# A change to a kernel

A Trainium2 kernel in raw Bass. Each change is traced through the code before it is run; then its result is given, and at the end why.

## The inputs

From the reference program:

~~~python
kernel_name = 'mk_xattn_ffn_d1_seqx_r4_1e96a1'
~~~

The reference program's inputs, by name, type and shape:

~~~text
x: float32 [4, 512, 256]
ctx_1024: float32 [4, 512, 256]
L0_xattn_Wq: float32 [256, 256]
L0_xattn_Wk: float32 [256, 256]
L0_xattn_Wv: float32 [256, 256]
L0_ffn_router_w: float32 [256, 64]
L0_ffn_router_b: float32 [64]
L0_ffn_w1: float32 [64, 256, 64]
L0_ffn_b1: float32 [64, 64]
L0_ffn_w2: float32 [64, 64, 256]
L0_ffn_b2: float32 [64, 256]
L0_ffn_sw1: float32 [2, 256, 512]
L0_ffn_sb1: float32 [2, 512]
L0_ffn_sw2: float32 [2, 512, 256]
L0_ffn_sb2: float32 [2, 256]
~~~

## The kernel

This version passes the check below. Parts that the changes do not touch are left out, as marked.

~~~python
from contextlib import ExitStack
import numpy as np
import concourse.bass as bass
from concourse import mybir
F32 = mybir.dt.float32
F32R = mybir.dt.float32r
ALU = mybir.AluOpType
ACT = mybir.ActivationFunctionType
AX_X = mybir.AxisListType.X
P = 128
GAMMA, THETA, SCALE_BASE, EPS = 0.96875, 10000.0, 512.0, 1e-5
TOP = 8
def build(nc, x, ctxT, wqkv, router_w, router_b, w_ffn, b1T, b2, sb2T, ident, table_q, table_k, decay, out):
    _, BT, D = x.shape
    B, _, KT, L = ctxT.shape
    E = router_w.shape[2]
    CHUNKS = w_ffn.shape[0]
    TURNS = CHUNKS // 2
    ROUTED = E // 2
    H = P // 2
    LT = L // P
    T = B * L
    HALF = T // 2
    BLK = 512
    NBLK = HALF // BLK
    HT = HALF // P
    assert 2 * E == P and D == 256 and KT == 2 and L == BLK and NBLK == 2 and BT == B * LT
    cw_dram = nc.dram_tensor("cw_by_expert", [E, T], F32, kind="Internal").ap()
    with ExitStack() as st:
        def sb(name, shape, dt=F32):
            return st.enter_context(nc.sbuf_tensor(name, shape, dt))
        def sem(name):
            return st.enter_context(nc.semaphore(name))
        ps = [st.enter_context(nc.psum_tensor(f"ps{i}", [P, 2, BLK], F32)) for i in range(4)]
        x_sb = sb("x_sb", [P, BT, D])
        xn_hi = sb("xn_hi", [P, KT, T], F32R)
        xn_lo = sb("xn_lo", [P, KT, T], F32R)
# ... lines 38 to 42 left out
        w_raw = sb("w_raw", [P, 3, KT, D])
        w_hi = sb("w_hi", [P, 3, KT, D], F32R)
        w_lo = sb("w_lo", [P, 3, KT, D], F32R)
        rw_raw = sb("rw_raw", [P, KT, E])
        rw_hi = sb("rw_hi", [P, KT, E], F32R)
        rw_lo = sb("rw_lo", [P, KT, E], F32R)
        rb_sb = sb("rb_sb", [P, E])
        xn = sb("xn", [P, LT, D])
        xn2 = sb("xn2", [P, LT, D])
# ... lines 52 to 55 left out
        outT = sb("outT", [P, KT, HALF])
# ... lines 57 to 60 left out
        SOFF = [sum(L - P * j for j in range(m)) for m in range(LT + 1)]
# ... lines 62 to 86 left out
        w1_raw = sb("w1_raw", [P, 2, KT, P])
        w2_raw = sb("w2_raw", [P, 2, D])
        w1_hi = sb("w1_hi", [P, 2, KT, P], F32R)
        w1_lo = sb("w1_lo", [P, 2, KT, P], F32R)
        w2_hi = sb("w2_hi", [P, 2, D], F32R)
        w2_lo = sb("w2_lo", [P, 2, D], F32R)
        b1_sb = sb("b1_sb", [P, NBLK, CHUNKS])
        sb2_sb = sb("sb2_sb", [P, 2, KT])
        sb2s = sb("sb2s", [P, KT])
# ... lines 96 to 98 left out
        s_ident, s_tabq, s_tabk, s_decay = sem("s_ident"), sem("s_tabq"), sem("s_tabk"), sem("s_decay")
        s_w = [sem(f"s_win{i}") for i in range(3)]
        s_rw, s_rb, s_small = sem("s_rw"), sem("s_rb"), sem("s_small")
        s_x = [sem(f"s_xin{b}") for b in range(B)]
        s_ctx = [sem(f"s_ctxin{b}") for b in range(B)]
        s_whi, s_wlo, s_rwhi, s_rwlo = sem("s_whi"), sem("s_wlo"), sem("s_rwhi"), sem("s_rwlo")
        s_mh, s_sb2s = sem("s_mh"), sem("s_sb2s")
        s_b2hi, s_b2hilo = sem("s_b2hi"), sem("s_b2hilo")
        s_st1, s_mv1, s_ve1, s_rs1, s_sm1, s_sh1, s_xn = (
            sem("s_st1"), sem("s_mv1"), sem("s_ve1"), sem("s_rs1"), sem("s_sm1"), sem("s_sh1"), sem("s_xn"))
# ... lines 109 to 111 left out
        s_rotq, s_rotk, s_q, s_k, s_v = sem("s_rotq"), sem("s_rotk"), sem("s_q"), sem("s_k"), sem("s_v")
# ... lines 113 to 122 left out
        s_w1in = [sem(f"s_w1in{i}") for i in range(2)]
        s_w2in = [sem(f"s_w2in{i}") for i in range(2)]
        s_cwb = [sem(f"s_cwbin{i}") for i in range(2)]
        s_w1hi, s_w1lo, s_w2hi, s_w2lo = sem("s_w1hi"), sem("s_w1lo"), sem("s_w2hi"), sem("s_w2lo")
        s_up, s_silu, s_hcw, s_hhi, s_hlo, s_down = (
            sem("s_up"), sem("s_silu"), sem("s_hcw"), sem("s_hhi"), sem("s_hlo"), sem("s_down"))
        s_outT, s_pout, s_y, s_store = sem("s_outT"), sem("s_pout"), sem("s_y"), sem("s_store")
        def f32(ap):
            return ap.bitcast(F32)
        def three(pe, dst, l_hi, l_lo, r_hi, r_lo, first, last):
            pe.matmul(dst, l_hi, r_lo, start=first, stop=False)
            pe.matmul(dst, l_lo, r_hi, start=False, stop=False)
            return pe.matmul(dst, l_hi, r_hi, start=False, stop=last)
        def score_ps(m):
            n = L - m * P
            return ps[0][:, m, 0:n] if m < 2 else ps[1][:, 0, (m - 2) * 2 * P:(m - 2) * 2 * P + n]
        def over_chunks(eng, half, step):
            step(half, 0, True, False)
            with eng.Fori(1, ROUTED // 2) as i:
                step(half, i, False, False)
            with eng.Fori(ROUTED // 2, TURNS - 1) as i:
                step(half, i, False, True)
            step(half, TURNS - 1, False, True)
        block = st.enter_context(nc.Block())
        @block.sync
        def _(sp):
            def load_x(b):
                sp.dma_start(x_sb[:, b * LT:(b + 1) * LT, :], x[:, b * LT:(b + 1) * LT, :]).then_inc(s_x[b], 16)
            def load_w(i):
                sp.dma_start(w_raw[:, i], wqkv[:, i]).then_inc(s_w[i], 16)
            load_w(1)
            sp.dma_start(cT[:, 0], ctxT[0]).then_inc(s_ctx[0], 16)
            load_x(0)
            load_w(2)
            sp.dma_start(id_sb[:], ident).then_inc(s_ident, 16)
            sp.dma_start(tabk_sb[:], table_k).then_inc(s_tabk, 16)
            load_w(0)
            sp.dma_start(tabq_sb[:], table_q).then_inc(s_tabq, 16)
            load_x(1)
            sp.dma_start(cT[:, 1], ctxT[1]).then_inc(s_ctx[1], 16)
            sp.dma_start(decay_sb[:], decay).then_inc(s_decay, 16)
            sp.dma_start(rw_raw[:], router_w).then_inc(s_rw, 16)
            sp.dma_start(rb_sb[:], router_b.partition_broadcast(P)).then_inc(s_rb, 16)
            for i in range(NBLK):
                sp.dma_start(b1_sb[:, i], b1T).then_inc(s_small, 16)
            sp.dma_start(sb2_sb[:], sb2T).then_inc(s_small, 16)
            for i in range(2):
                sp.dma_start(b2_raw[i * E:(i + 1) * E, :], b2).then_inc(s_small, 16)
            for b in range(2, B):
                load_x(b)
                sp.wait_ge(s_cTlo, b - 1)
                sp.dma_start(cT[:, b % 2], ctxT[b]).then_inc(s_ctx[b], 16)
            def load_w1(c, slot):
                sp.dma_start(w1_raw[:, slot], w_ffn[bass.ds(c, 1), :, 0:KT * P]
                             .rearrange("o p (k h) -> p (o k) h", k=KT)).then_inc(s_w1in[slot], 16)
            def step(half, i, first, shared):
                for slot in range(2):
                    c = i * 2 + slot
                    g = c + half * CHUNKS
                    ahead = (c + 1) % CHUNKS if isinstance(c, int) else c + 1
                    if not (half and isinstance(c, int) and c == CHUNKS - 1):
                        if not (half == 0 and first and slot == 0):
                            sp.wait_ge(s_w1lo, g)
                        load_w1(ahead, 1 - slot)
                    if not (first and half == 0):
                        sp.wait_ge(s_w2lo, g - 1)
                    sp.dma_start(w2_raw[:, slot], w_ffn[bass.ds(c, 1), :, KT * P:]
                                 .rearrange("o p n -> p (o n)")).then_inc(s_w2in[slot], 16)
                    if shared:
                        continue
                    if first and slot == 0:
                        for b in range(half * NBLK, (half + 1) * NBLK):
                            sp.wait_ge(s_cwout[b], 16)
                        if half == 0:
                            sp.wait_ge(s_k, B)
                    if not (first and half == 0):
                        sp.wait_ge(s_hcw, NBLK * (c + half * ROUTED - 1))
                    for e in range(2):
                        sp.dma_start(cwb[e * H:(e + 1) * H, slot, :],
                                     cw_dram[bass.ds(c * 2 + e, 1), half * HALF:(half + 1) * HALF]
                                     .broadcast_to([H, HALF])).then_inc(s_cwb[slot], 16)
            load_w1(0, 0)
            for half in range(2):
                over_chunks(sp, half, step)
        @block.tensor
        def _(pe):
            def transpose_x(b, dst):
                pe.wait_ge(s_xn, b + 1)
                for k in range(KT):
                    for t in range(LT):
                        last = pe.transpose(dst[:, k, t * P:(t + 1) * P], xn[:, t, k * P:(k + 1) * P], id_sb[:])
                last.then_inc(s_pxT, 1)
            def project(which, dst, src_hi, src_lo, done):
                for par in range(2):
                    for k in range(KT):
                        cols = slice(par * P, (par + 1) * P)
                        last = three(pe, dst[:, par, :], w_hi[:, which, k, cols], w_lo[:, which, k, cols],
                                     src_hi[:, k, :], src_lo[:, k, :], k == 0, k == KT - 1)
                last.then_inc(done, 1)
            def project_q(b):
                pe.wait_ge(s_xTlo, b + 1)
                if b >= 1:
                    pe.wait_ge(s_sc, 2 * b - 1)
                project(0, ps[0], xT_hi, xT_lo, s_pq)
            def project_k(b):
                pe.wait_ge(s_cTlo, b + 1)
                if b >= 1:
                    pe.wait_ge(s_sc, 2 * b)
                if b >= 3:
                    pe.wait_ge(s_cwlo, b - 2)
                project(1, ps[1], cT_hi, cT_lo, s_pk)
            def project_v(b):
                if b >= 1:
                    pe.wait_ge(s_x2, b)
                for t in range(LT):
                    for k in range(KT):
                        rows = slice(t * P, (t + 1) * P)
                        last = three(pe, ps[3][:, t // 2, (t % 2) * D:(t % 2 + 1) * D], cT_hi[:, k, rows],
                                     cT_lo[:, k, rows], w_hi[:, 2, k, :], w_lo[:, 2, k, :], k == 0, k == KT - 1)
                last.then_inc(s_pv, 1)
            def scores(b, pair):
                for m in (2 * pair, 2 * pair + 1):
                    for par in range(2):
                        last = pe.matmul(score_ps(m), k_[:, par, m * P:(m + 1) * P], q[:, par, m * P:L],
                                         start=par == 0, stop=par == 1)
                last.then_inc(s_ps, 1)
# ... lines 249 to 257 left out
            def transpose_x2(b):
                pe.wait_ge(s_xn2, b + 1)
                if b >= 1:
                    pe.wait_ge(s_lg, b)
                for k in range(KT):
                    for t in range(LT):
                        last = pe.transpose(ps[2][:, k, t * P:(t + 1) * P], xn2[:, t, k * P:(k + 1) * P], id_sb[:])
                last.then_inc(s_px2T, 1)
            def logits(b):
                pe.wait_ge(s_x2Tlo, b + 1)
                if b == 0:
                    pe.wait_ge(s_rwlo, 1)
                for t in range(LT):
                    rows = slice(b * L + t * P, b * L + (t + 1) * P)
                    for k in range(KT):
                        last = three(pe, ps[2][:, 0, t * E:(t + 1) * E], xn_hi[:, k, rows], xn_lo[:, k, rows],
                                     rw_hi[:, k, :], rw_lo[:, k, :], k == 0, k == KT - 1)
                last.then_inc(s_plg, 1)
            def transpose_cw(b, dst):
                pe.wait_ge(s_cw, b + 1)
                for t in range(LT):
                    last = pe.transpose(dst[:, t * P:(t + 1) * P], cw[:, t], id_sb[:])
                last.then_inc(s_pcw, 1)
            pe.wait_ge(s_wlo, 1)
            project_k(0)
            pe.wait_ge(s_wlo, 2)
            project_v(0)
            pe.wait_ge(s_ident, 16)
            transpose_x(0, ps[2])
            pe.wait_ge(s_wlo, 3)
            project_q(0)
            pe.wait_ge(s_rotq, 1)
            transpose_x(1, ps[0])
            for b in range(B):
                pe.wait_ge(s_q, b + 1)
                pe.wait_ge(s_k, b + 1)
                pe.wait_ge(s_xTlo, min(b + 2, B))
                scores(b, 0)
                scores(b, 1)
                if b >= 2:
                    transpose_cw(b - 2, ps[1][:, 1, :])
# ... lines 299 to 306 left out
                if b + 1 < B:
                    project_v(b + 1)
                if b + 2 < B:
                    pe.wait_ge(s_rotq, b + 2)
                    transpose_x(b + 2, ps[0])
            def up(half, slot):
                for n in range(NBLK):
                    cols = slice(half * HALF + n * BLK, half * HALF + (n + 1) * BLK)
                    for k in range(KT):
                        last = three(pe, ps[slot][:, n, :], w1_hi[:, slot, k, :], w1_lo[:, slot, k, :],
                                     xn_hi[:, k, cols], xn_lo[:, k, cols], k == 0, k == KT - 1)
                    last.then_inc(s_up, 1)
            def down(slot, g, end):
                pe.wait_ge(s_w2lo, g + 1)
                for n in range(NBLK):
                    pe.wait_ge(s_hlo, NBLK * g + n + 1)
                    for k in range(KT):
                        cols = slice(k * P, (k + 1) * P)
                        last = three(pe, ps[2 + k][:, n, :], w2_hi[:, slot, cols], w2_lo[:, slot, cols],
                                     h_hi[:, slot, n, :], h_lo[:, slot, n, :], False, end)
                last.then_inc(s_down, 1)
            def step(half, i, first, shared):
                for slot in range(2):
                    c = i * 2 + slot
                    g = c + half * CHUNKS
                    pe.wait_ge(s_w1lo, g + 1)
                    if first:
                        if half:
                            pe.wait_ge(s_y, slot + 1)
                    else:
                        pe.wait_ge(s_silu, NBLK * (g - 1))
                    up(half, slot)
                    if first and slot == 0:
                        if half == 0:
                            transpose_x2(B - 1)
                            pe.wait_ge(s_x2, B)
                            transpose_cw(B - 2, ps[3][:, 0, :])
                        continue
                    if first:
                        if half:
                            pe.wait_ge(s_outT, KT)
                        else:
                            logits(B - 1)
                            pe.wait_ge(s_lg, B)
                            pe.wait_ge(s_cwlo, B - 1)
                            pe.wait_ge(s_b2hilo, 2)
                        for k in range(KT):
                            for n in range(NBLK):
                                rows = slice(half * HALF + n * BLK, half * HALF + (n + 1) * BLK)
                                dst, cols = ps[2 + k][:, n, :], slice(k * P, (k + 1) * P)
                                pe.matmul(dst, b2_hilo[:, cols], cw_hi[:, rows], start=True, stop=False)
                                pe.matmul(dst, b2_hilo[0:E, cols], cw_lo[:, rows], start=False, stop=False)
                    down(1 - slot, g - 1, False)
                    if first and half == 0:
                        pe.wait_ge(s_silu, NBLK)
                        transpose_cw(B - 1, ps[0][:, 0, :])
                        pe.wait_ge(s_cwlo, B)
            for half in range(2):
                over_chunks(pe, half, step)
                down(1, (half + 1) * CHUNKS - 1, True)
                pe.wait_ge(s_silu, NBLK * (half + 1) * CHUNKS)
                pe.wait_ge(s_outT, (half + 1) * KT)
                for piece in range(2):
                    for t in range(HT // 2):
                        for k in range(KT):
                            at = (piece * HT // 2 + t) * P
                            last = pe.transpose(ps[piece][:, t // 2, (t % 2) * D + k * P:(t % 2) * D + (k + 1) * P],
                                                outT[:, k, at:at + P], id_sb[:])
                    last.then_inc(s_pout, 1)
        @block.scalar
        def _(act):
            def w_split(i):
                act.wait_ge(s_w[i], 16)
                act.copy(w_hi[:, i], w_raw[:, i]).then_inc(s_whi, 1)
            def ctx_hi(b):
                act.wait_ge(s_ctx[b], 16)
                if b >= 1:
                    act.wait_ge(s_pv, b)
                act.copy(cT_hi[:], cT[:, b % 2]).then_inc(s_cThi, 1)
            def x_hi(b, src):
                act.wait_ge(s_pxT, b + 1)
                if b >= 1:
                    act.wait_ge(s_pq, b)
                act.copy(xT_hi[:], src[:]).then_inc(s_xThi, 1)
            def normalise(b, which, dst, s_shift, s_used, s_done):
                act.wait_ge(s_shift, b + 1)
                if b >= 1:
                    act.wait_ge(s_used, b)
                for t in range(LT):
                    last = act.activation(dst[:, t, :], x_sb[:, b * LT + t, :], ACT.Identity,
                                          bias=shift[:, which, t:t + 1], scale=rstd[:, which, t:t + 1])
                last.then_inc(s_done, 1)
            def v_copy(b):
                act.wait_ge(s_pv, b + 1)
                if b >= 1:
                    act.wait_ge(s_po, b)
                act.copy(v[:], ps[3][:].rearrange("p a (t d) -> p (a t) d", d=D)).then_inc(s_v, 1)
            def x2_hi(b):
                act.wait_ge(s_px2T, b + 1)
                act.copy(xn_hi[:, :, b * L:(b + 1) * L], ps[2][:]).then_inc(s_x2Thi, 1)
            def exps(b):
                act.wait_ge(s_lsh, b + 1)
                if b >= 1:
                    act.wait_ge(s_sel, b)
                act.activation(ex[:], lsh[:], ACT.Exp).then_inc(s_ex, 1)
            def cw_copy(b, src):
                act.wait_ge(s_pcw, b + 1)
                if b >= 1:
                    act.wait_ge(s_cwout[b - 1], 16)
                act.copy(cwT[:], src[0:E, :]).then_inc(s_cwT, 1)
                act.copy(cw_hi[:, b * L:(b + 1) * L], src).then_inc(s_cwhi, 1)
            w_split(1)
            ctx_hi(0)
            w_split(2)
            normalise(0, 0, xn, s_sh1, s_pxT, s_xn)
            w_split(0)
            v_copy(0)
            x_hi(0, ps[2])
            normalise(1, 0, xn, s_sh1, s_pxT, s_xn)
            ctx_hi(1)
            x_hi(1, ps[0])
            act.wait_ge(s_rw, 16)
            act.copy(rw_hi[:], rw_raw[:]).then_inc(s_rwhi, 1)
            act.wait_ge(s_small, 80)
            act.copy(b2_hi[:], b2_raw[:]).then_inc(s_b2hi, 1)
            act.copy(b2_hilo[0:E], b2_raw[0:E]).then_inc(s_b2hilo, 1)
            for b in range(B):
                if b + 2 < B:
# ... lines 435 to 440 left out
                if b + 1 < B:
                    v_copy(b + 1)
                if b + 2 < B:
                    x_hi(b + 2, ps[0])
                    ctx_hi(b + 2)
                normalise(b, 1, xn2, s_sh2, s_px2T, s_xn2)
            def w1_split(slot, load):
                act.wait_ge(s_w1in[slot], load * 16)
                act.copy(w1_hi[:, slot], w1_raw[:, slot]).then_inc(s_w1hi, 1)
            def w2_split(slot, load):
                act.wait_ge(s_w2in[slot], load * 16)
                act.copy(w2_hi[:, slot], w2_raw[:, slot]).then_inc(s_w2hi, 1)
            def step(half, i, first, shared):
                for slot in range(2):
                    c = i * 2 + slot
                    g = c + half * CHUNKS
                    turn = i + half * TURNS
                    end = half and isinstance(c, int) and i == TURNS - 1
                    for n in range(NBLK):
                        act.wait_ge(s_up, NBLK * g + n + 1)
                        if first and half == 0:
                            act.wait_ge(s_ps, 2 * B)
                        else:
                            act.wait_ge(s_hlo, NBLK * (g - 2) + n + 1)
                        act.activation(h[:, slot, n], ps[slot][:, n, :], ACT.Silu,
                                       bias=b1_sb[:, n, bass.ds(c, 1)]).then_inc(s_silu, 1)
                    if not end:
                        w1_split(slot, turn + 2)
                    if first and half == 0 and slot == 0:
                        x2_hi(B - 1)
                        cw_copy(B - 2, ps[3][:, 0, :])
                    for n in range(NBLK):
                        if shared:
                            act.wait_ge(s_silu, NBLK * g + n + 1)
                        else:
                            act.wait_ge(s_hcw, NBLK * (c + half * ROUTED) + n + 1)
                        if not (first and half == 0):
                            act.wait_ge(s_down, g - 1)
                        act.copy(h_hi[:, slot, n], h[:, slot, n]).then_inc(s_hhi, 1)
                    if first and half == 0 and slot:
                        exps(B - 1)
                    if not (end and slot):
                        if not (first and half == 0 and slot == 0):
                            act.wait_ge(s_down, g)
                        w2_split(1 - slot, turn + 1 + slot)
                    if first and half == 0 and slot:
                        cw_copy(B - 1, ps[0][:, 0, :])
                        act.preload_act_table(ACT.Silu)
            w1_split(0, 1)
            w1_split(1, 1)
            w2_split(0, 1)
            for half in range(2):
                over_chunks(act, half, step)
                act.wait_ge(s_down, (half + 1) * CHUNKS)
                act.wait_ge(s_sb2s, 1)
                if half:
                    act.wait_ge(s_pout, 2)
                for k in range(KT):
                    act.activation(outT[:, k, :], ps[2 + k][:].rearrange("p a n -> p (a n)"), ACT.Identity,
                                   bias=sb2s[:, k:k + 1]).then_inc(s_outT, 1)
        @block.vector
        def _(dve):
            def stats_of(b, which, s_st, s_mv, s_shift):
                if b >= 1:
                    dve.wait_ge(s_shift, b)
                for t in range(LT):
                    dve.bn_stats(stats[:, which, t, :], x_sb[:, b * LT + t, :]).then_inc(s_st, 1)
                dve.wait_ge(s_st, LT * (b + 1))
                for t in range(LT):
                    dve.bn_aggr(mv[:, which, t, :], stats[:, which, t, :]).then_inc(s_mv, 1)
            def w_rest(i, count):
                dve.wait_ge(s_whi, count)
                dve.tensor_tensor(w_lo[:, i], w_raw[:, i], f32(w_hi[:, i]), ALU.subtract).then_inc(s_wlo, 1)
            def x_lo(b, src):
                dve.wait_ge(s_xThi, b + 1)
                dve.tensor_tensor(xT_lo[:], src[:], f32(xT_hi[:]), ALU.subtract).then_inc(s_xTlo, 1)
            def rotate(b, src, table, rot, s_src, s_used, s_done):
                dve.wait_ge(s_src, b + 1)
                if b >= 1:
                    dve.wait_ge(s_used, b)
                for par in range(2):
                    last = dve.tensor_tensor(rot[par], src[:, par:par + 1, :].broadcast_to([P, 2, L]), table[:],
                                             ALU.mult)
                last.then_inc(s_done, 1)
            def decayed(b, pair):
# ... lines 526 to 530 left out
                last.then_inc(s_sc, 1)
            def x2_lo(b):
                dve.wait_ge(s_x2Thi, b + 1)
                cols = slice(b * L, (b + 1) * L)
                dve.tensor_tensor(xn_lo[:, :, cols], ps[2][:], f32(xn_hi[:, :, cols]), ALU.subtract).then_inc(s_x2Tlo, 1)
            def route_1(b):
                dve.wait_ge(s_plg, b + 1)
                dve.tensor_tensor(lg[:], ps[2][:, 0, 0:LT * E].rearrange("p (t e) -> p t e", e=E),
                                  rb_sb[:].unsqueeze(1).broadcast_to([P, LT, E]), ALU.add).then_inc(s_lg, 1)
                dve.wait_ge(s_lg, b + 1)
                dve.tensor_reduce(lmax[:], lg[:], AX_X, ALU.max).then_inc(s_lmax, 1)
                dve.wait_ge(s_lmax, b + 1)
                dve.tensor_tensor(lsh[:], lg[:], lmax[:].unsqueeze(2).broadcast_to([P, LT, E]),
                                  ALU.subtract).then_inc(s_lsh, 1)
            def route_2(b):
                dve.wait_ge(s_ex, b + 1)
                for t in range(LT):
                    dve.max(top[:, t, :], ex[:, t, :]).then_inc(s_top, 1)
                dve.wait_ge(s_top, LT * (b + 1))
                for t in range(LT):
                    dve.match_replace(rest[:, t, :], top[:, t, :], ex[:, t, :], 0.0).then_inc(s_rest, 1)
                dve.tensor_reduce(tsum[:], top[:], AX_X, ALU.add).then_inc(s_tsum, 1)
                dve.wait_ge(s_rest, LT * (b + 1))
                dve.tensor_tensor(sel[:], ex[:], rest[:], ALU.subtract).then_inc(s_sel, 1)
                dve.wait_ge(s_tsum, b + 1)
                dve.reciprocal(rsum[:], tsum[:]).then_inc(s_rsum, 1)
                dve.wait_ge(s_sel, b + 1)
                dve.wait_ge(s_rsum, b + 1)
                if b >= 1:
                    dve.wait_ge(s_pcw, b)
                for i in range(2):
                    last = dve.tensor_tensor(cw[:, :, i * E:(i + 1) * E], sel[:],
                                             rsum[:].unsqueeze(2).broadcast_to([P, LT, E]), ALU.mult)
                last.then_inc(s_cw, 1)
            def cw_rest(b, src):
                dve.wait_ge(s_cwhi, b + 1)
                cols = slice(b * L, (b + 1) * L)
                dve.tensor_tensor(cw_lo[:, cols], src[0:E, :], f32(cw_hi[0:E, cols]), ALU.subtract).then_inc(s_cwlo, 1)
            def attended(b):
                dve.wait_ge(s_po, b + 1)
                rows = x_sb[:, b * LT:(b + 1) * LT, :]
                dve.tensor_tensor(rows, ps[3][:].rearrange("p a (t d) -> p (a t) d", d=D), rows, ALU.add).then_inc(s_x2, 1)
            def attended_stats(b):
                dve.wait_ge(s_x2, b + 1)
                stats_of(b, 1, s_st2, s_mv2, s_sh2)
            def combine_q(b):
                dve.wait_ge(s_rotq, b + 1)
                if b >= 1:
                    dve.wait_ge(s_ps, 2 * b)
                dve.tensor_tensor(q[:, 0, :], rot_q[0][:, 0, :], rot_q[1][:, 1, :], ALU.subtract)
                dve.tensor_tensor(q[:, 1, :], rot_q[0][:, 1, :], rot_q[1][:, 0, :], ALU.add).then_inc(s_q, 1)
            w_rest(1, 1)
            dve.wait_ge(s_cThi, 1)
            dve.tensor_tensor(cT_lo[:], cT[:, 0], f32(cT_hi[:]), ALU.subtract).then_inc(s_cTlo, 1)
            dve.wait_ge(s_x[0], 16)
            stats_of(0, 0, s_st1, s_mv1, s_sh1)
# ... lines 587 to 593 left out
            dve.wait_ge(s_tabq, 16)
            rotate(0, ps[0], tabq_sb, rot_q, s_pq, s_q, s_rotq)
            combine_q(0)
            x_lo(1, ps[0])
            dve.wait_ge(s_rwhi, 1)
            dve.tensor_tensor(rw_lo[:], rw_raw[:], f32(rw_hi[:]), ALU.subtract).then_inc(s_rwlo, 1)
            dve.wait_ge(s_small, 80)
            dve.tensor_tensor(sb2s[:], sb2_sb[:, 0, :], sb2_sb[:, 1, :], ALU.add).then_inc(s_sb2s, 1)
            dve.wait_ge(s_b2hi, 1)
            dve.tensor_tensor(b2_hilo[E:2 * E], b2_raw[E:2 * E], f32(b2_hi[E:2 * E]), ALU.subtract).then_inc(s_b2hilo, 1)
            dve.wait_ge(s_decay, 16)
            dve.wait_ge(s_rb, 16)
            for b in range(B):
# ... lines 607 to 621 left out
                    route_1(b - 1)
                attended_stats(b)
                if b + 2 < B:
                    x_lo(b + 2, ps[0])
                if b >= 1:
                    route_2(b - 1)
            def w1_rest(slot, count):
                dve.wait_ge(s_w1hi, count)
                dve.tensor_tensor(w1_lo[:, slot], w1_raw[:, slot], f32(w1_hi[:, slot]), ALU.subtract).then_inc(s_w1lo, 1)
            def w2_rest(slot, count):
                dve.wait_ge(s_w2hi, count)
                dve.tensor_tensor(w2_lo[:, slot], w2_raw[:, slot], f32(w2_hi[:, slot]), ALU.subtract).then_inc(s_w2lo, 1)
            def step(half, i, first, shared):
                for slot in range(2):
                    c = i * 2 + slot
                    g = c + half * CHUNKS
                    end = half and isinstance(c, int) and i == TURNS - 1
                    if not shared:
                        turn = i + half * (ROUTED // 2)
                        dve.wait_ge(s_cwb[slot], turn * 32 + 32)
                        for n in range(NBLK):
                            dve.wait_ge(s_silu, NBLK * g + n + 1)
                            dve.tensor_tensor(h[:, slot, n], h[:, slot, n], cwb[:, slot, n * BLK:(n + 1) * BLK],
                                              ALU.mult).then_inc(s_hcw, 1)
                    if not end:
                        w1_rest(slot, g + 3)
                    if first and half == 0 and slot == 0:
                        x2_lo(B - 1)
                        cw_rest(B - 2, ps[3][:, 0, :])
                    for n in range(NBLK):
                        dve.wait_ge(s_hhi, NBLK * g + n + 1)
                        dve.tensor_tensor(h_lo[:, slot, n], h[:, slot, n], f32(h_hi[:, slot, n]),
                                          ALU.subtract).then_inc(s_hlo, 1)
                    if first and half == 0 and slot:
                        route_1(B - 1)
                    if not (end and slot):
                        w2_rest(1 - slot, g + 2)
                    if first and half == 0 and slot:
                        route_2(B - 1)
                        cw_rest(B - 1, ps[0][:, 0, :])
            w1_rest(0, 1)
            w1_rest(1, 2)
            w2_rest(0, 1)
            for half in range(2):
                over_chunks(dve, half, step)
                for piece in range(2):
                    dve.wait_ge(s_pout, 2 * half + piece + 1)
                    at = half * HT + piece * HT // 2
                    rows = x_sb[:, at:at + HT // 2, :]
                    dve.tensor_tensor(rows, ps[piece][:].rearrange("p a (t d) -> p (a t) d", d=D), rows,
                                      ALU.add).then_inc(s_y, 1)
        @block.gpsimd
        def _(pool):
            pool.memset(minus_half[:], -0.5).then_inc(s_mh, 1)
            pool.wait_ge(s_mh, 1)
            def scale_shift(b, which, s_mv, s_used, s_ve, s_rs, s_sm, s_shift):
                pool.wait_ge(s_mv, LT * (b + 1))
                if b >= 1:
                    pool.wait_ge(s_used, b)
                pool.tensor_scalar(veps[:, which, :], mv[:, which, :, 1], EPS, None, ALU.add).then_inc(s_ve, 1)
                pool.wait_ge(s_ve, b + 1)
                pool.tensor_tensor(rstd[:, which, :], veps[:, which, :], minus_half[:], ALU.pow).then_inc(s_rs, 1)
                pool.wait_ge(s_rs, b + 1)
                pool.tensor_tensor(scaled_mean[:, which, :], mv[:, which, :, 0], rstd[:, which, :], ALU.mult).then_inc(s_sm, 1)
                pool.wait_ge(s_sm, b + 1)
                pool.tensor_scalar(shift[:, which, :], scaled_mean[:, which, :], -1.0, None, ALU.mult).then_inc(s_shift, 1)
            def combine_k(b):
                pool.wait_ge(s_rotk, b + 1)
                if b >= 1:
                    pool.wait_ge(s_ps, 2 * b)
                pool.tensor_tensor(k_[:, 0, :], rot_k[0][:, 0, :], rot_k[1][:, 1, :], ALU.subtract)
                pool.tensor_tensor(k_[:, 1, :], rot_k[0][:, 1, :], rot_k[1][:, 0, :], ALU.add).then_inc(s_k, 1)
            def ctx_lo(b):
                pool.wait_ge(s_cThi, b + 1)
                pool.tensor_tensor(cT_lo[:], cT[:, b % 2], f32(cT_hi[:]), ALU.subtract).then_inc(s_cTlo, 1)
            def cw_store(b):
                pool.wait_ge(s_cwT, b + 1)
                pool.dma_start(cw_dram[:, b * L:(b + 1) * L], cwT[:]).then_inc(s_cwout[b], 16)
            rows_1 = (0, s_mv1, s_xn, s_ve1, s_rs1, s_sm1, s_sh1)
            rows_2 = (1, s_mv2, s_xn2, s_ve2, s_rs2, s_sm2, s_sh2)
            scale_shift(0, *rows_1)
            scale_shift(1, *rows_1)
            combine_k(0)
            ctx_lo(1)
            for b in range(B):
                if b + 2 < B:
                    scale_shift(b + 2, *rows_1)
                if b >= 2:
                    cw_store(b - 2)
                if b + 1 < B:
                    combine_k(b + 1)
                scale_shift(b, *rows_2)
                if b + 2 < B:
                    ctx_lo(b + 2)
            cw_store(B - 2)
            cw_store(B - 1)
            for n in range(4):
                pool.wait_ge(s_y, n + 1)
                rows = slice(n * HT // 2, (n + 1) * HT // 2)
                pool.dma_start(out[:, rows], x_sb[:, rows]).then_inc(s_store, 16)
            pool.wait_ge(s_store, 4 * 16)
def shape_constants(L, D):
    f = np.float32
    half = D // 2
    scale_vec = (np.arange(0, D, 2, dtype=f) + f(0.4 * D)) / f(1.4 * D)
    pos = np.arange(L, dtype=f)
    scale = scale_vec[None, :] ** (pos / f(SCALE_BASE))[:, None]
    freqs = f(1.0) / f(THETA) ** (np.arange(half, dtype=f) / f(half))
    angle = pos[:, None] * freqs[None, :]
    sin, cos = np.sin(angle), np.cos(angle)
    inverse = f(1.0) / scale
    rot_q = np.stack([(cos * scale).T, (sin * scale).T], axis=1)
    rot_k = np.stack([(cos * inverse).T, (sin * inverse).T], axis=1)
    diff = np.arange(L, dtype=f)[None, :] - np.arange(P, dtype=f)[:, None]
    decay = np.where(diff >= 0, f(GAMMA) ** np.maximum(diff, 0), f(0.0))
    return {"rot_q": rot_q.astype(f), "rot_k": rot_k.astype(f), "decay": decay.astype(f),
            "ident": np.eye(P, dtype=f)}
def laid_out(inputs):
    a = {k: np.asarray(v) for k, v in inputs.items()}
    x, ctx = a["x"], a["ctx_1024"]
    B, L, D = x.shape
    KT, LT = D // P, L // P
    E, _, H = a["L0_ffn_w1"].shape
    ES, _, HS = a["L0_ffn_sw1"].shape
    PAIR, CS = P // H, HS // P
    def rows_by_kt(w):
        return w.reshape(KT, P, w.shape[1]).transpose(1, 0, 2)
    def even_odd(w):
        return np.concatenate([w[:, 0::2], w[:, 1::2]], axis=1)
# ... lines 751 to 767 left out
_NAMES = ["x", "ctxT", "wqkv", "router_w", "router_b", "w_ffn", "b1T", "b2", "sb2T",
          "ident", "rot_q", "rot_k", "decay"]
def kernel(**inputs):
    import concourse.bacc as bacc
    from concourse.bass_utils import run_bass_kernel_spmd
    B, L, D = inputs["x"].shape
# ... lines 774 to 777 left out
    for name in _NAMES:
        a = np.ascontiguousarray(laid[name])
        arrays[f"in_{name}"] = a
        args.append(nc.dram_tensor(f"in_{name}", a.shape, mybir.dt.from_np(a.dtype), kind="ExternalInput").ap())
    out = nc.dram_tensor("out_rows", (P, B * L // P, D), F32, kind="ExternalOutput").ap()
# ... lines 783 to 786 left out
~~~

## The check

Each version is built for the chip and then run in the instruction-level simulator with its race detector on. The run must end, and the outputs must be finite and agree with the reference within bounds. A version can fail by a data race, a semaphore race, a deadlock, NaN or inf, wrong values, a read of memory that it has not written, or a refusal by the build. The simulator fills memory that was never written with NaN and refuses most reads of bytes that still belong to an earlier tile.

## Change 1, to the kernel above

~~~diff
--- before.py
+++ after.py
@@ -43,9 +43,7 @@
         w_raw = sb("w_raw", [P, 3, KT, D])
         w_hi = sb("w_hi", [P, 3, KT, D], F32R)
         w_lo = sb("w_lo", [P, 3, KT, D], F32R)
-        rw_raw = sb("rw_raw", [P, KT, E])
-        rw_hi = sb("rw_hi", [P, KT, E], F32R)
-        rw_lo = sb("rw_lo", [P, KT, E], F32R)
+        rw_sb = sb("rw_sb", [P, KT, E])
         rb_sb = sb("rb_sb", [P, E])
         xn = sb("xn", [P, LT, D])
         xn2 = sb("xn2", [P, LT, D])
@@ -101,7 +99,7 @@
         s_rw, s_rb, s_small = sem("s_rw"), sem("s_rb"), sem("s_small")
         s_x = [sem(f"s_xin{b}") for b in range(B)]
         s_ctx = [sem(f"s_ctxin{b}") for b in range(B)]
-        s_whi, s_wlo, s_rwhi, s_rwlo = sem("s_whi"), sem("s_wlo"), sem("s_rwhi"), sem("s_rwlo")
+        s_whi, s_wlo = sem("s_whi"), sem("s_wlo")
         s_mh, s_sb2s = sem("s_mh"), sem("s_sb2s")
         s_b2hi, s_b2hilo = sem("s_b2hi"), sem("s_b2hilo")
         s_st1, s_mv1, s_ve1, s_rs1, s_sm1, s_sh1, s_xn = (
@@ -126,7 +124,9 @@
         s_w1hi, s_w1lo, s_w2hi, s_w2lo = sem("s_w1hi"), sem("s_w1lo"), sem("s_w2hi"), sem("s_w2lo")
         s_up, s_silu, s_hcw, s_hhi, s_hlo, s_down = (
             sem("s_up"), sem("s_silu"), sem("s_hcw"), sem("s_hhi"), sem("s_hlo"), sem("s_down"))
-        s_outT, s_pout, s_y, s_store = sem("s_outT"), sem("s_pout"), sem("s_y"), sem("s_store")
+        s_sums, s_pout, s_y = sem("s_sums"), sem("s_pout"), sem("s_y")
+        s_store = [sem(f"s_store{half}") for half in range(2)]
+        s_outT = [sem(f"s_outT{k}") for k in range(KT)]
         def f32(ap):
             return ap.bitcast(F32)
         def three(pe, dst, l_hi, l_lo, r_hi, r_lo, first, last):
@@ -156,12 +156,12 @@
             load_w(2)
             sp.dma_start(id_sb[:], ident).then_inc(s_ident, 16)
             sp.dma_start(tabk_sb[:], table_k).then_inc(s_tabk, 16)
+            load_x(1)
             load_w(0)
             sp.dma_start(tabq_sb[:], table_q).then_inc(s_tabq, 16)
-            load_x(1)
             sp.dma_start(cT[:, 1], ctxT[1]).then_inc(s_ctx[1], 16)
             sp.dma_start(decay_sb[:], decay).then_inc(s_decay, 16)
-            sp.dma_start(rw_raw[:], router_w).then_inc(s_rw, 16)
+            sp.dma_start(rw_sb[:], router_w).then_inc(s_rw, 16)
             sp.dma_start(rb_sb[:], router_b.partition_broadcast(P)).then_inc(s_rb, 16)
             for i in range(NBLK):
                 sp.dma_start(b1_sb[:, i], b1T).then_inc(s_small, 16)
@@ -204,6 +204,11 @@
             load_w1(0, 0)
             for half in range(2):
                 over_chunks(sp, half, step)
+            for n in range(NBLK, 2 * NBLK):
+                sp.wait_ge(s_y, n + 1)
+                rows = slice(n * LT, (n + 1) * LT)
+                sp.dma_start(out[:, rows], x_sb[:, rows]).then_inc(s_store[1], 16)
+            sp.wait_ge(s_store[1], 16 * NBLK)
         @block.tensor
         def _(pe):
             def transpose_x(b, dst):
@@ -266,12 +271,13 @@
             def logits(b):
                 pe.wait_ge(s_x2Tlo, b + 1)
                 if b == 0:
-                    pe.wait_ge(s_rwlo, 1)
+                    pe.wait_ge(s_rw, 16)
                 for t in range(LT):
                     rows = slice(b * L + t * P, b * L + (t + 1) * P)
                     for k in range(KT):
-                        last = three(pe, ps[2][:, 0, t * E:(t + 1) * E], xn_hi[:, k, rows], xn_lo[:, k, rows],
-                                     rw_hi[:, k, :], rw_lo[:, k, :], k == 0, k == KT - 1)
+                        for part in (xn_lo, xn_hi):
+                            last = pe.matmul(ps[2][:, 0, t * E:(t + 1) * E], f32(part[:, k, rows]), rw_sb[:, k, :],
+                                             start=k == 0 and part is xn_lo, stop=k == KT - 1 and part is xn_hi)
                 last.then_inc(s_plg, 1)
             def transpose_cw(b, dst):
                 pe.wait_ge(s_cw, b + 1)
@@ -280,19 +286,19 @@
                 last.then_inc(s_pcw, 1)
             pe.wait_ge(s_wlo, 1)
             project_k(0)
+            pe.wait_ge(s_ident, 16)
+            transpose_x(0, ps[2])
             pe.wait_ge(s_wlo, 2)
             project_v(0)
-            pe.wait_ge(s_ident, 16)
-            transpose_x(0, ps[2])
             pe.wait_ge(s_wlo, 3)
             project_q(0)
-            pe.wait_ge(s_rotq, 1)
-            transpose_x(1, ps[0])
+            pe.wait_ge(s_rotk, 1)
+            transpose_x(1, ps[1])
             for b in range(B):
                 pe.wait_ge(s_q, b + 1)
                 pe.wait_ge(s_k, b + 1)
+                scores(b, 0)
                 pe.wait_ge(s_xTlo, min(b + 2, B))
-                scores(b, 0)
                 scores(b, 1)
                 if b >= 2:
                     transpose_cw(b - 2, ps[1][:, 1, :])
@@ -307,8 +313,8 @@
                 if b + 1 < B:
                     project_v(b + 1)
                 if b + 2 < B:
-                    pe.wait_ge(s_rotq, b + 2)
-                    transpose_x(b + 2, ps[0])
+                    pe.wait_ge(s_rotk, b + 2)
+                    transpose_x(b + 2, ps[1])
             def up(half, slot):
                 for n in range(NBLK):
                     cols = slice(half * HALF + n * BLK, half * HALF + (n + 1) * BLK)
@@ -324,6 +330,8 @@
                         cols = slice(k * P, (k + 1) * P)
                         last = three(pe, ps[2 + k][:, n, :], w2_hi[:, slot, cols], w2_lo[:, slot, cols],
                                      h_hi[:, slot, n, :], h_lo[:, slot, n, :], False, end)
+                    if end and n == 0:
+                        last.then_inc(s_sums, 1)
                 last.then_inc(s_down, 1)
             def step(half, i, first, shared):
                 for slot in range(2):
@@ -337,15 +345,15 @@
                         pe.wait_ge(s_silu, NBLK * (g - 1))
                     up(half, slot)
                     if first and slot == 0:
-                        if half == 0:
+                        continue
+                    if first:
+                        if half:
+                            for k in range(KT):
+                                pe.wait_ge(s_outT[k], NBLK)
+                        else:
                             transpose_x2(B - 1)
                             pe.wait_ge(s_x2, B)
                             transpose_cw(B - 2, ps[3][:, 0, :])
-                        continue
-                    if first:
-                        if half:
-                            pe.wait_ge(s_outT, KT)
-                        else:
                             logits(B - 1)
                             pe.wait_ge(s_lg, B)
                             pe.wait_ge(s_cwlo, B - 1)
@@ -365,12 +373,13 @@
                 over_chunks(pe, half, step)
                 down(1, (half + 1) * CHUNKS - 1, True)
                 pe.wait_ge(s_silu, NBLK * (half + 1) * CHUNKS)
-                pe.wait_ge(s_outT, (half + 1) * KT)
-                for piece in range(2):
-                    for t in range(HT // 2):
+                for n in range(NBLK):
+                    for k in range(KT):
+                        pe.wait_ge(s_outT[k], NBLK * half + n + 1)
+                    for t in range(LT):
                         for k in range(KT):
-                            at = (piece * HT // 2 + t) * P
-                            last = pe.transpose(ps[piece][:, t // 2, (t % 2) * D + k * P:(t % 2) * D + (k + 1) * P],
+                            at = n * BLK + t * P
+                            last = pe.transpose(ps[n][:, t // 2, (t % 2) * D + k * P:(t % 2) * D + (k + 1) * P],
                                                 outT[:, k, at:at + P], id_sb[:])
                     last.then_inc(s_pout, 1)
         @block.scalar
@@ -415,18 +424,22 @@
                     act.wait_ge(s_cwout[b - 1], 16)
                 act.copy(cwT[:], src[0:E, :]).then_inc(s_cwT, 1)
                 act.copy(cw_hi[:, b * L:(b + 1) * L], src).then_inc(s_cwhi, 1)
+            def w1_split(slot, load):
+                act.wait_ge(s_w1in[slot], load * 16)
+                act.copy(w1_hi[:, slot], w1_raw[:, slot]).then_inc(s_w1hi, 1)
+            def w2_split(slot, load):
+                act.wait_ge(s_w2in[slot], load * 16)
+                act.copy(w2_hi[:, slot], w2_raw[:, slot]).then_inc(s_w2hi, 1)
             w_split(1)
             ctx_hi(0)
             w_split(2)
             normalise(0, 0, xn, s_sh1, s_pxT, s_xn)
             w_split(0)
-            v_copy(0)
             x_hi(0, ps[2])
             normalise(1, 0, xn, s_sh1, s_pxT, s_xn)
+            v_copy(0)
+            x_hi(1, ps[1])
             ctx_hi(1)
-            x_hi(1, ps[0])
-            act.wait_ge(s_rw, 16)
-            act.copy(rw_hi[:], rw_raw[:]).then_inc(s_rwhi, 1)
             act.wait_ge(s_small, 80)
             act.copy(b2_hi[:], b2_raw[:]).then_inc(s_b2hi, 1)
             act.copy(b2_hilo[0:E], b2_raw[0:E]).then_inc(s_b2hilo, 1)
@@ -441,15 +454,13 @@
                 if b + 1 < B:
                     v_copy(b + 1)
                 if b + 2 < B:
-                    x_hi(b + 2, ps[0])
+                    x_hi(b + 2, ps[1])
                     ctx_hi(b + 2)
                 normalise(b, 1, xn2, s_sh2, s_px2T, s_xn2)
-            def w1_split(slot, load):
-                act.wait_ge(s_w1in[slot], load * 16)
-                act.copy(w1_hi[:, slot], w1_raw[:, slot]).then_inc(s_w1hi, 1)
-            def w2_split(slot, load):
-                act.wait_ge(s_w2in[slot], load * 16)
-                act.copy(w2_hi[:, slot], w2_raw[:, slot]).then_inc(s_w2hi, 1)
+                if b == 1:
+                    w1_split(0, 1)
+                    w1_split(1, 1)
+                    w2_split(0, 1)
             def step(half, i, first, shared):
                 for slot in range(2):
                     c = i * 2 + slot
@@ -466,9 +477,6 @@
                                        bias=b1_sb[:, n, bass.ds(c, 1)]).then_inc(s_silu, 1)
                     if not end:
                         w1_split(slot, turn + 2)
-                    if first and half == 0 and slot == 0:
-                        x2_hi(B - 1)
-                        cw_copy(B - 2, ps[3][:, 0, :])
                     for n in range(NBLK):
                         if shared:
                             act.wait_ge(s_silu, NBLK * g + n + 1)
@@ -478,6 +486,8 @@
                             act.wait_ge(s_down, g - 1)
                         act.copy(h_hi[:, slot, n], h[:, slot, n]).then_inc(s_hhi, 1)
                     if first and half == 0 and slot:
+                        x2_hi(B - 1)
+                        cw_copy(B - 2, ps[3][:, 0, :])
                         exps(B - 1)
                     if not (end and slot):
                         if not (first and half == 0 and slot == 0):
@@ -486,18 +496,18 @@
                     if first and half == 0 and slot:
                         cw_copy(B - 1, ps[0][:, 0, :])
                         act.preload_act_table(ACT.Silu)
-            w1_split(0, 1)
-            w1_split(1, 1)
-            w2_split(0, 1)
             for half in range(2):
                 over_chunks(act, half, step)
-                act.wait_ge(s_down, (half + 1) * CHUNKS)
+                if half:
+                    act.wait_ge(s_pout, NBLK)
                 act.wait_ge(s_sb2s, 1)
-                if half:
-                    act.wait_ge(s_pout, 2)
-                for k in range(KT):
-                    act.activation(outT[:, k, :], ps[2 + k][:].rearrange("p a n -> p (a n)"), ACT.Identity,
-                                   bias=sb2s[:, k:k + 1]).then_inc(s_outT, 1)
+                for n in range(NBLK):
+                    if n == 0:
+                        act.wait_ge(s_sums, half + 1)
+                    else:
+                        act.wait_ge(s_down, (half + 1) * CHUNKS)
+                    act.activation(outT[:, 0, n * BLK:(n + 1) * BLK], ps[2][:, n, :], ACT.Identity,
+                                   bias=sb2s[:, 0:1]).then_inc(s_outT[0], 1)
         @block.vector
         def _(dve):
             def stats_of(b, which, s_st, s_mv, s_shift):
@@ -579,6 +589,12 @@
                     dve.wait_ge(s_ps, 2 * b)
                 dve.tensor_tensor(q[:, 0, :], rot_q[0][:, 0, :], rot_q[1][:, 1, :], ALU.subtract)
                 dve.tensor_tensor(q[:, 1, :], rot_q[0][:, 1, :], rot_q[1][:, 0, :], ALU.add).then_inc(s_q, 1)
+            def w1_rest(slot, count):
+                dve.wait_ge(s_w1hi, count)
+                dve.tensor_tensor(w1_lo[:, slot], w1_raw[:, slot], f32(w1_hi[:, slot]), ALU.subtract).then_inc(s_w1lo, 1)
+            def w2_rest(slot, count):
+                dve.wait_ge(s_w2hi, count)
+                dve.tensor_tensor(w2_lo[:, slot], w2_raw[:, slot], f32(w2_hi[:, slot]), ALU.subtract).then_inc(s_w2lo, 1)
             w_rest(1, 1)
             dve.wait_ge(s_cThi, 1)
             dve.tensor_tensor(cT_lo[:], cT[:, 0], f32(cT_hi[:]), ALU.subtract).then_inc(s_cTlo, 1)
@@ -594,9 +610,7 @@
             dve.wait_ge(s_tabq, 16)
             rotate(0, ps[0], tabq_sb, rot_q, s_pq, s_q, s_rotq)
             combine_q(0)
-            x_lo(1, ps[0])
-            dve.wait_ge(s_rwhi, 1)
-            dve.tensor_tensor(rw_lo[:], rw_raw[:], f32(rw_hi[:]), ALU.subtract).then_inc(s_rwlo, 1)
+            x_lo(1, ps[1])
             dve.wait_ge(s_small, 80)
             dve.tensor_tensor(sb2s[:], sb2_sb[:, 0, :], sb2_sb[:, 1, :], ALU.add).then_inc(s_sb2s, 1)
             dve.wait_ge(s_b2hi, 1)
@@ -622,15 +636,13 @@
                     route_1(b - 1)
                 attended_stats(b)
                 if b + 2 < B:
-                    x_lo(b + 2, ps[0])
+                    x_lo(b + 2, ps[1])
                 if b >= 1:
                     route_2(b - 1)
-            def w1_rest(slot, count):
-                dve.wait_ge(s_w1hi, count)
-                dve.tensor_tensor(w1_lo[:, slot], w1_raw[:, slot], f32(w1_hi[:, slot]), ALU.subtract).then_inc(s_w1lo, 1)
-            def w2_rest(slot, count):
-                dve.wait_ge(s_w2hi, count)
-                dve.tensor_tensor(w2_lo[:, slot], w2_raw[:, slot], f32(w2_hi[:, slot]), ALU.subtract).then_inc(s_w2lo, 1)
+                if b == 1:
+                    w1_rest(0, 1)
+                    w1_rest(1, 2)
+                    w2_rest(0, 1)
             def step(half, i, first, shared):
                 for slot in range(2):
                     c = i * 2 + slot
@@ -645,30 +657,35 @@
                                               ALU.mult).then_inc(s_hcw, 1)
                     if not end:
                         w1_rest(slot, g + 3)
-                    if first and half == 0 and slot == 0:
-                        x2_lo(B - 1)
-                        cw_rest(B - 2, ps[3][:, 0, :])
                     for n in range(NBLK):
                         dve.wait_ge(s_hhi, NBLK * g + n + 1)
                         dve.tensor_tensor(h_lo[:, slot, n], h[:, slot, n], f32(h_hi[:, slot, n]),
                                           ALU.subtract).then_inc(s_hlo, 1)
                     if first and half == 0 and slot:
+                        x2_lo(B - 1)
+                        cw_rest(B - 2, ps[3][:, 0, :])
                         route_1(B - 1)
                     if not (end and slot):
                         w2_rest(1 - slot, g + 2)
                     if first and half == 0 and slot:
                         route_2(B - 1)
                         cw_rest(B - 1, ps[0][:, 0, :])
-            w1_rest(0, 1)
-            w1_rest(1, 2)
-            w2_rest(0, 1)
             for half in range(2):
                 over_chunks(dve, half, step)
-                for piece in range(2):
-                    dve.wait_ge(s_pout, 2 * half + piece + 1)
-                    at = half * HT + piece * HT // 2
-                    rows = x_sb[:, at:at + HT // 2, :]
-                    dve.tensor_tensor(rows, ps[piece][:].rearrange("p a (t d) -> p (a t) d", d=D), rows,
+                if half:
+                    dve.wait_ge(s_pout, NBLK)
+                for n in range(NBLK):
+                    if n == 0:
+                        dve.wait_ge(s_sums, half + 1)
+                    else:
+                        dve.wait_ge(s_down, (half + 1) * CHUNKS)
+                    dve.tensor_scalar(outT[:, 1, n * BLK:(n + 1) * BLK], ps[3][:, n, :], sb2s[:, 1:2], None,
+                                      ALU.add).then_inc(s_outT[1], 1)
+                for n in range(NBLK):
+                    dve.wait_ge(s_pout, NBLK * half + n + 1)
+                    at = (half * NBLK + n) * LT
+                    rows = x_sb[:, at:at + LT, :]
+                    dve.tensor_tensor(rows, ps[n][:].rearrange("p a (t d) -> p (a t) d", d=D), rows,
                                       ALU.add).then_inc(s_y, 1)
         @block.gpsimd
         def _(pool):
@@ -715,11 +732,11 @@
                     ctx_lo(b + 2)
             cw_store(B - 2)
             cw_store(B - 1)
-            for n in range(4):
+            for n in range(NBLK):
                 pool.wait_ge(s_y, n + 1)
-                rows = slice(n * HT // 2, (n + 1) * HT // 2)
-                pool.dma_start(out[:, rows], x_sb[:, rows]).then_inc(s_store, 16)
-            pool.wait_ge(s_store, 4 * 16)
+                rows = slice(n * LT, (n + 1) * LT)
+                pool.dma_start(out[:, rows], x_sb[:, rows]).then_inc(s_store[0], 16)
+            pool.wait_ge(s_store[0], 16 * NBLK)
 def shape_constants(L, D):
     f = np.float32
     half = D // 2
~~~

### Trace

1. The hunks, in order:
- Buffers: `rw_raw/rw_hi/rw_lo` become one F32 `rw_sb`.
- Semaphores: `s_rwhi/s_rwlo` go; `s_sums`, two `s_store` and two `s_outT` come.
- SP: `load_x(1)` is issued earlier, the router load goes to `rw_sb`, and SP stores rows of n=2,3.
- - PE: fp32 `logits`; prologue reordered; x transposes 1..3 go to `ps[1]` behind `s_rotk`; the `s_xTlo` wait sits between the two score pairs; `s_sums` in `down` after block n=0, with `end`; x2/cw work of the last batches moves from slot 0 to slot 1; the output transposes wait per block.
- ACT: prologue reordered; the first w1/w2 splits move to `b == 1`; x2_hi/cw_copy move to slot 1; ACT keeps `outT[:,0]`.
- DVE: matching moves; DVE writes `outT[:,1]`.
- Pool: stores n=0,1 only.

2. Constants: `NBLK == 2` and L=512 give T=2048, B=4, LT=4, HT=8. `HT // 2` equals LT, so new row slices equal the old ones.

3. Router operands. `rw_sb` is written by SP under `s_rw`, and PE waits `s_rw, 16` at b=0. The stationary operand is `f32(part[...])`, [128,128]; the moving one is [128,64]; both are F32. start is set on k=0 with `xn_lo`, stop on k=1 with `xn_hi`: four matmuls per t. Groups in the same bank run one after another on disjoint columns, so a later start clearing bits harms no open group. `s_x2Tlo` covers both parts, since `x2_lo` waits `s_x2Thi`. Legal and ordered.

4. Prologue, a possible cycle? PE: K, transpose 0, V, Q, transpose 1. ACT: split 1, `ctx_hi(0)`, split 2, normalise 0, split 0, `x_hi(0)`, normalise 1, `v_copy(0)`, `x_hi(1)`, `ctx_hi(1)`. `x_hi(0)` needs `s_pxT` 1, which PE now gives before V. `normalise(1)` needs that same count. `v_copy` needs `s_pv` 1, after `s_wlo` 2; its split precedes it on ACT. `x_hi(1)` needs `s_pxT` 2, after `s_rotk` 1. Lines 587 to 593 are left out and unchanged; ACT still provides splits 2 and 0 before `x_hi(0)`. No printed edge points back.

5. `ps[1]` as transpose target. K(0) is read by rotate; PE waits `s_rotk, 1` before `transpose_x(1, ps[1])`. `x_hi(1)` reads, then `x_lo(1)` after `s_xThi`. `scores(0,0)` touches only `ps[0]`, whose Q reader is complete through `s_q`. `scores(0,1)` writes `ps[1]` bank 0 after `s_xTlo >= 2`. Middle trip b=1: `transpose_x(3, ps[1])` waits `s_rotk >= 3`; then b=2 waits `s_xTlo >= 4` before pair 1 and before `transpose_cw(0)` in bank 1. That closes this use. The rotate of k inside the loop is left out; `combine_k(b + 1)` in pool trip b needs the same count.

6. Early w1/w2 splits, deadlock? SP issues `load_w1(0, 0)`, then `load_w1(1,1)` and w2 slot 0 without any wait, all before its `s_cwout` waits. SP's earlier waits are `s_cTlo` 1 and 2, met by the prologue. ACT at b=1 therefore gets its three loads. Counts stay `s_w1lo` 2, `s_w2lo` 1. No hang.

7. What did the late `w1_rest` order before? PE's `up(0, 0)` waits `s_w1lo >= 1`, which used to follow the whole DVE loop; now it follows DVE trip 1. `up` slot 0 writes `ps[0]`: its last reader is `decayed(3,0)`, whose result attend consumes; attend is left out. `up` slot 1 writes both banks of `ps[1]`, with only `s_w1lo >= 2` before it. Bank 1 last held `transpose_cw(1)` from b=3, read by ACT and DVE. The explicit `s_cwlo, B - 1` comes after this `up`. Can PE reach it before `cw_rest(1)` ends? The loop's `cw_rest`, and PE lines 299 to 306, are left out. Batch 2's transpose and logits must lie in those lines, and `logits(2)` waits `s_x2Tlo >= 3`; attend needs the decayed scores. If `cw_rest(1)` precedes either on DVE, in-order completion covers it. `project_k(b + 1)` waits `s_cwlo >= b - 1`, so at b=2 that subtraction comes before the rotate of k(3), which suggests an early place. Open, but not shown as a fault.

8. Other inputs of the early `up`: columns 0..1023 of `xn_hi/xn_lo` belong to batches 0 and 1, both waited for by earlier `logits` on PE. `silu` into `h` still waits `s_ps, 2 * B`.

9. First FFN turn by hand. PE: up 0, up 1, x2 transpose (`s_lg >= 3`), cw(2) after `s_x2 >= 4`, logits(3). ACT slot 0 does silu, split, `h_hi` after `s_hcw`, `w2_split(1,1)`; slot 1 does `h_hi`, then `x2_hi(3)`, `cw_copy(2)`, `exps(3)`. DVE mirrors this: `h_lo`, `x2_lo(3)`, `cw_rest(2)`, `route_1(3)`. PE then has `s_lg` 4, `s_cwlo` 3, runs the bias matmuls and `down` 0. ACT's `s_down >= 1` releases `w2_split(0,2)`, DVE's `w2_rest(0,3)` then `route_2(3)`, which PE's `transpose_cw(3)` awaits. SP's second loads need `s_w1lo` 1 and 2 and `s_w2lo` 1, all met. The chain moves forward.

10. Tail. With end, n=0 gives `s_sums` after both k groups of bank 0; n=1 gives `s_down`. ACT reads `ps[2]` bank 0 and DVE `ps[3]` bank 0 while PE writes bank 1; the Trainium skill's PSUM page says different banks do not collide. Each reads bank 1 after `s_down >= CHUNKS`. PE waits both `s_outT` at `2*half + n + 1`, and silu for `ps[0]`, `ps[1]`.

11. Half 1 starts with `s_y >= 1`, `2` for the `ps` reuse and `s_outT[k] >= 2` before bias matmuls. Both writers wait `s_pout >= 2` before rewriting `outT`. All reuse closes.

12. DVE's `tensor_scalar` has one PSUM tensor and `sb2s` as a [P,1] scalar: legal. Does it read `sb2s` unwaited? The Trainium skill's VectorE page warns that same-engine program order alone does not make a read-after-write safe. Here DVE itself later waits on `s_lg` from a still later DVE instruction; the queue is strict FIFO, so the write is long complete.

13. Stores: pool waits `s_y` 1, 2 and then 32 on `s_store[0]`; SP waits 3, 4 and 32 on `s_store[1]`. Separate semaphores, full counts, disjoint rows.

14. Weighing: no printed line yields a failure. The riskiest new access is `up` slot 1 on `ps[1]` bank 1 against `cw_rest(1)`, closed, if at all, by the batch 2 `s_x2Tlo` wait or attend's waits; a data race there is the main alternative. The forecast is a pass.

Verdict before the run: it passes the check (chance of passing: 66 in 100).

### Result

The version passed the check.

## Why change 1 passed

A near version failed with a semaphore race:

~~~text
SemaphoreRace: DVE (I-2639) increments semaphore 194:s_outT from 2 to 3 and is not ordered after PE (I-1149)'s wait for it >= 2, which can be met by Activation (I-1882) (incremented it to 2) and also by this update: on hardware the wait may pass after either.
~~~

From that version to this one (the hunks that bear on the fault; 3 others are left out):

~~~diff
--- before.py
+++ after.py
@@ -125,6 +125,7 @@
         s_up, s_silu, s_hcw, s_hhi, s_hlo, s_down = (
             sem("s_up"), sem("s_silu"), sem("s_hcw"), sem("s_hhi"), sem("s_hlo"), sem("s_down"))
-        s_sums, s_outT, s_pout, s_y, s_store = (
-            sem("s_sums"), sem("s_outT"), sem("s_pout"), sem("s_y"), sem("s_store"))
+        s_sums, s_pout, s_y = sem("s_sums"), sem("s_pout"), sem("s_y")
+        s_store = [sem(f"s_store{half}") for half in range(2)]
+        s_outT = [sem(f"s_outT{k}") for k in range(KT)]
         def f32(ap):
             return ap.bitcast(F32)
@@ -373,5 +375,6 @@
                 pe.wait_ge(s_silu, NBLK * (half + 1) * CHUNKS)
                 for n in range(NBLK):
-                    pe.wait_ge(s_outT, KT * (NBLK * half + n + 1))
+                    for k in range(KT):
+                        pe.wait_ge(s_outT[k], NBLK * half + n + 1)
                     for t in range(LT):
                         for k in range(KT):
@@ -505,5 +508,5 @@
                         act.wait_ge(s_down, (half + 1) * CHUNKS)
                     act.activation(outT[:, 0, n * BLK:(n + 1) * BLK], ps[2][:, n, :], ACT.Identity,
-                                   bias=sb2s[:, 0:1]).then_inc(s_outT, 1)
+                                   bias=sb2s[:, 0:1]).then_inc(s_outT[0], 1)
         @block.vector
         def _(dve):
@@ -678,5 +681,5 @@
                         dve.wait_ge(s_down, (half + 1) * CHUNKS)
                     dve.tensor_scalar(outT[:, 1, n * BLK:(n + 1) * BLK], ps[3][:, n, :], sb2s[:, 1:2], None,
-                                      ALU.add).then_inc(s_outT, 1)
+                                      ALU.add).then_inc(s_outT[1], 1)
                 for n in range(NBLK):
                     dve.wait_ge(s_pout, NBLK * half + n + 1)
~~~

The easiest place to break is the output tail. `outT` now has two writers: ACT fills `outT[:, 0, ...]` and DVE fills `outT[:, 1, ...]`, block n=0 then n=1, and nothing orders one engine against the other.

In the near version both raised one `s_outT`, and PE waited `KT * (NBLK * half + n + 1)`, which is 2 for the first block. Two increments from ACT alone, or any mix of ACT and DVE, give 2. The message reports this ambiguity: Activation (I-1882) raises it to 2, while DVE (I-2639), from 2 to 3, is not ordered after PE's wait and could also meet it. With two ACT increments, PE would transpose a DVE block not yet written. The message does not say which engine made the first increment, so it does not show whether the run took that order.

Here `s_outT = [sem(f"s_outT{k}") for k in range(KT)]` gives each writer its own count, and PE runs `pe.wait_ge(s_outT[k], NBLK * half + n + 1)` for both k. A count of 1 can then mean only that writer's block 0. Across halves, `act.wait_ge(s_pout, NBLK)` and `dve.wait_ge(s_pout, NBLK)` hold the third increment until PE has passed the waits for 2 in the tail of half 0. PE's later wait for 2, in the first turn of half 1, is ordered before that increment by the writers' wait for `s_sums` 2.

The deciding rule, that an increment which a wait did not count and which could also meet it must be ordered after that wait or after the increments it counted, is the one behind the message. In the kernel before the change ACT alone raised `s_outT`.

On a chip. No chip run of this version is shown, and a pass in the simulator leaves that open.

The trace in hindsight. The forecast was right. Steps 10 and 11 decided it: PE waits on both `s_outT` counts, and both writers wait `s_pout >= 2` before rewriting. The trace did not test whether other increments could meet those waits, which is the near version's fault, so the main risk is closed only in part. Step 7 rested on left-out lines and a guess about where `cw_rest(1)` stands; step 5 also leaned on left-out rotate lines. The pass settles both doubts for the simulator only. The race ranked as the main alternative in step 14 did not appear.

To carry over. When a change splits one producer's work between two engines that nothing orders, check for each wait on a shared semaphore whether an increment that it does not count is ordered neither after the wait nor after the increments that it counts; one semaphore per writer, each waited for, removes that ambiguity.
